# A change to a kernel

A Trainium2 kernel in raw Bass. Each change is traced through the code before it is run; then its result is given, and at the end why.

## The inputs

From the reference program:

~~~python
kernel_name = 'mk_rec_standalone_d1_rec_r8_f9ca40'
~~~

The reference program's inputs, by name, type and shape:

~~~text
r_user_idx: int32 [512]
r_context_idx: int32 [512, 3]
L0_rec_edge_index: int32 [2, 200000]
L0_rec_user_emb: float32 [12500, 32]
L0_rec_service_emb: float32 [6250, 32]
L0_rec_W1: float32 [32, 32]
L0_rec_b1: float32 [32]
L0_rec_W2: float32 [32, 32]
L0_rec_b2: float32 [32]
L0_rec_fc_W: float32 [128, 6250]
L0_rec_fc_b: float32 [6250]
~~~

## The kernel

This version passes the check below. Parts that the changes do not touch are left out, as marked.

~~~python
import concourse.bass as bass
from concourse import mybir
from contextlib import ExitStack
F32 = mybir.dt.float32
F16 = mybir.dt.float16
BF16 = mybir.dt.bfloat16
FP8 = mybir.dt.float8e4
FP8W = mybir.dt.float8e5
I32 = mybir.dt.int32
I16 = mybir.dt.int16
U8 = mybir.dt.uint8
U16 = mybir.dt.uint16
# ... lines 13 to 16 left out
P = 128
D = 32
D3 = 3 * D
N = 6250
NH = -(-N // P)
# ... lines 22 to 27 left out
USED = EC + 1
JH = -(-USED // P)
T = JH * P
# ... lines 31 to 34 left out
BANK = 512
PLO = 7
LEVELS = 16
SUBC = 1 << (LEVELS - PLO)
# ... lines 39 to 44 stand in the diff
SHORT = 12
assert NS == 4 and T - MAIN == P and USED - MAIN <= 1 << SHORT - PLO
GUARD = 1 << 29
K_DCH, K_BLK, K_DST = 21, 15, 7
PAD_KEY = GUARD | 63 << K_DCH | 63 << K_BLK
# ... lines 50 to 58 stand in the diff
GC = 4
SIZES = [1, 2, 2] + [GC] * 11
NG = len(SIZES)
NW = -(-NH // GC)
PAIR = 8
BANKS = 6
# ... lines 65 to 73 stand in the diff
LOAD_PARTS = 4
FC_PART = 1568
UNIT = 2.0 ** -9
# ... lines 77 to 81 left out
SLOT_BYTES = NH * GC * P
# ... lines 83 to 88 left out
def float_of_bits(bits):
    import numpy as np
    return float(np.array([bits], np.int32).view(np.float32)[0])
def sort_plan():
    plan, domain = [], "T"
    for level in range(1, LEVELS + 1):
        for bit in range(level - 1, -1, -1):
            d = "T" if bit < PLO else "J"
            if d != domain:
                plan.append(("turn", level, domain))
# ... lines 99 to 101 left out
def batch_cols(n):
    return n * BCOL, (n + 1) * BCOL if n < NBATCH - 1 else USED
def chunks_of(g):
    return SIZES[g]
def first_chunk(g):
    return sum(SIZES[1:g]) if g else sum(SIZES[1:])
def fetched_before(g):
    return sum(SIZES[:g])
# ... lines 110 to 128 left out
def pairs_before(g):
    return sum(pairs_of(k) for k in range(g))
def gcn_kernel(nc, user_idx, context_idx, edge_index, user_emb, service_emb,
               W1, b1, W2, b2, fc_W, fc_b, out):
# ... lines 133 to 140 stand in the diff
    NCH = [(c, min(BANK, N - c)) for c in range(0, N, BANK)]
    ZC = [(c, min(16, NH - c)) for c in range(0, NH, 16)]
    ctx = ExitStack()
    with ctx:
        def sem(name):
            return ctx.enter_context(nc.semaphore(name))
        def sb(name, shape, dt):
            return ctx.enter_context(nc.sbuf_tensor(name, shape, dt))
        diff = sb("diff", [P, P], F32)
        ident = sb("ident", [P, P], F32)
# ... lines 151 to 160 left out
        chan_i = sb("chan_i", [P, PLO], I32)
        bit_i = sb("bit_i", [P, PLO], I32)
        guard_i = sb("guard_i", [P, 1], I32)
        unit_key = sb("unit_key", [P, NH], F32)
        sign = sb("sign", [P, PLO], F32)
        half2 = sb("half2", [P, 2], F32)
        base2 = sb("base2", [P, NQ2], F32)
        dch_i = sb("dch_i", [P, NH], I32)
        row_i = sb("row_i", [P, 3], I32)
# ... lines 170 to 172 left out
        step_i = sb("step_i", [P, NH], I32)
        wide_i = sb("wide_i", [P, NH], I32)
        same_bf = sb("same_bf", [P, NH], BF16)
        neg_low = sb("neg_low", [P, NH], F32)
        zero_row = sb("zero_row", [1, BANK], BF16)
# ... lines 178 to 180 left out
        deg = sb("deg", [P, NH], F32)
        dis = sb("dis", [P, NH], F32)
        tmp49 = sb("tmp49", [P, NH], F32)
# ... lines 184 to 197 stand in the diff
        xs = sb("xs", [P, 2, GC, D], F32)
        x_T = sb("x_T", [P, P], F32)
        uidx = sb("uidx", [P, BB], I32)
        cidx = sb("cidx", [P, BB, CTX], I32)
        idx_f = sb("idx_f", [P, BB * (CTX + 1)], F32)
        neg_f = sb("neg_f", [P, BB * (CTX + 1)], F32)
        ucl = sb("ucl", [P, BB], I32)
        ccl = sb("ccl", [P, BB * CTX], I32)
        feat = sb("feat", [P, BB, P], F32)
        ARENA = 181888
        arena = sb("arena", [P, ARENA], U8)
        def at(offset, size, dt):
            return arena[:, offset:offset + size].bitcast(dt)
        ADJ0 = 2 * OH_HALF
        adj_at = [ADJ0 + k * SLOT_BYTES for k in range(SLOTS)] + [0, SLOT_BYTES]
        adj8 = [at(o, SLOT_BYTES, FP8).rearrange("p (m c two) -> p m c two", c=P, two=2) for o in adj_at]
        adj16 = [at(o, SLOT_BYTES, U16) for o in adj_at[:SLOTS]]
        src32 = [at(h * OH_HALF, OH_SIDE, I32).rearrange("p (n k i) -> p i k n", k=4, i=8) for h in range(2)]
        dst32 = [at(h * OH_HALF + OH_SIDE, OH_SIDE, I32).rearrange("p (k i n) -> p i k n", k=4, i=8) for h in range(2)]
# ... lines 217 to 220 left out
        o = ADJ0 + SLOTS * SLOT_BYTES
# ... lines 222 to 224 left out
        code = at(o, NT * 4, I32)
        o += NT * 4
        mid_s, top_s, place_s, mid_d, top_d, place_d = (at(o + k * NT * 4, NT * 4, I32) for k in range(6))
# ... lines 228 to 236 left out
        X0_AT = ARENA - NH * D * 4
        X0 = at(X0_AT, NH * D * 4, F32).rearrange("p (h f) -> p h f", f=D)
        assert PARTS0 + 2 * PART_B <= X0_AT
        TB = T * 4
        SAME0 = adj_at[2]
        same = at(SAME0, JH * (P - MULT) * 4, F32).rearrange("p (j t) -> p j t", t=P - MULT)
        follow = at(SAME0 + TB, JH * MULT * 4, F32).rearrange("p (j k) -> p j k", k=MULT)
        same2 = at(SAME0 + TB + JH * MULT * 4, JH * MULT * 4, F32).rearrange("p (j k) -> p j k", k=MULT)
# ... lines 245 to 268 stand in the diff
        def wide(k):
            return at(k * GT * 4, GT * 4, F32)
        def wide3(k):
            return wide(k).rearrange("p (h f) -> p h f", f=D)
        g_lo, g_hi, g_src = wide(0), wide(1), wide(2).bitcast(I32)
        g_int = [wide(k).bitcast(I32) for k in (3, 4)]
# ... lines 275 to 281 left out
        g_stage = at(o, U * 4, I32)
        o += U * 4
        g_zero = arena[0:1, o:o + BANK * 4].bitcast(F32)
        E0 = ADJ0 + SLOTS * SLOT_BYTES
        OUT_W = [2 * BANK] * 5 + [N - 10 * BANK]
        OUT_AT = [sum(OUT_W[:k]) for k in range(len(OUT_W))]
# ... lines 288 to 291 left out
        pp = [ctx.enter_context(nc.psum_tensor(f"pp{k}", [P, 2 * BANK], F32)) for k in range(3)]
        psY = ctx.enter_context(nc.psum_tensor("psY", [P, BANK], F32))
        psX = ctx.enter_context(nc.psum_tensor("psX", [P, BANK], F32))
        ps = [pp[k // 2][:, k % 2 * BANK:(k % 2 + 1) * BANK] for k in range(4)]
        bank = lambda n: pp[n % BANKS // 2][:, n % 2 * BANK:(n % 2 + 1) * BANK]
        psT = psX[:, 200:200 + P]
        psZ = psX[:, 336:336 + P]
        ident_set, floats_set, bits_set = map(sem, ("ident_set", "floats_set", "bits_set"))
        dst_in, src_in, nodes_in, weights_in, heads_in, fc_in = map(sem, ("dst_in", "src_in", "nodes_in", "weights_in", "heads_in", "fc_in"))
        edges_set, consts, chain, sorted_to, front_sorted, turned, moved = map(sem, ("edges_set", "consts", "chain", "sorted_to", "front_sorted", "turned", "moved"))
# ... lines 302 to 307 stand in the diff
        clipped, masked, picked, fields, made1, hot_ready = map(sem, ("clipped", "masked", "picked", "fields", "made1", "hot_ready"))
        filled, evicted, y_done, y_set, x_set, x_turned, x_copied, z_done, x_done = map(sem, ("filled", "evicted", "y_done", "y_set", "x_set", "x_turned", "x_copied", "z_done", "x_done"))
        blocks_zero, w1_turned, w1_copied, w1_done, w1_set = map(sem, ("blocks_zero", "w1_turned", "w1_copied", "w1_done", "w1_set"))
        spilled = [sem(f"spilled{k}") for k in range(SLOTS)]
        loaded = [sem(f"loaded{k}") for k in range(5)]
        y2_done, y2_read, table_ready = map(sem, ("y2_done", "y2_read", "table_ready"))
        table_out = [sem(f"table_out{k}") for k in range(4)]
        rows_in = [sem(f"rows_in{b}") for b in range(BB)]
        feat_T, feat_copied, fc_mm, fc_read = map(sem, ("feat_T", "feat_copied", "fc_mm", "fc_read"))
        stored = [sem(f"stored{k}") for k in range(4)]
        g_edges, g_set, g_parted, g_x_ready, g_table, g_staged, g_stage_free = map(sem, ("g_edges", "g_set", "g_parted", "g_x_ready", "g_table", "g_staged", "g_stage_free"))
        g_slot_free, g_spread_ready, g_mm, g_summed, g_x_set, g_turned, g_added, g_turn, g_wide = map(sem, ("g_slot_free", "g_spread_ready", "g_mm", "g_summed", "g_x_set", "g_turned", "g_added", "g_turn", "g_wide"))
        g_copied, g_z, g_chain = map(sem, ("g_copied", "g_z", "g_chain"))
        g_rows_in = [sem(f"g_rows_in{k}") for k in range(U)]
        def walk(on_stage, on_turn):
            stages = turns = 0
            for n, step in enumerate(PLAN):
                if step[0] == "stage":
                    on_stage(step, n % 2, stages, turns)
                    stages += 1
                else:
                    on_turn(step, n % 2, stages, turns)
                    turns += 1
            return stages, turns
        skip = lambda *a: None
        STAGES, TURNS = walk(skip, skip)
        sorted_rows = keys[len(PLAN) % 2]
        rows = sorted_rows.rearrange("p (j t) -> p j t", t=P)
        TURN_STAGES = []
        walk(skip, lambda step, cur, stages, turns: TURN_STAGES.append(stages))
        cols_of = lambda level: T if level <= SHORT else MAIN
        pieces_of = lambda level: [(q, c, w) for q, (c, w) in enumerate(CHUNKS) if c < cols_of(level)]
        PIECES = [0]
        walk(skip, lambda step, cur, stages, turns: PIECES.append(PIECES[-1] + len(pieces_of(step[1]))))
        halves_of = lambda level, left: left == "T" or level == LEVELS or 1 << level - PLO < P
        SHORT_DONE = SHORT * (SHORT + 1) // 2
        LAST_TURN, DONE_TURN = TURNS - 1, TURNS - 2
        HIST_END = DONE_TURN - 2
        def share_of(total, turn_weight, stages, turns):
            end = TURN_STAGES[HIST_END] + turn_weight * HIST_END
            return min(total, -(-total * (stages + turn_weight * turns) // end))
        def units_by(stages, turns):
            early = min(EARLY_UNITS, -(-EARLY_UNITS * stages // EARLY_BY))
            return early + -(-(NBATCH * UNITS - EARLY_UNITS) * min(turns, HIST_END + 1) // (HIST_END + 1))
        def words_by(stages, turns):
            first = TURN_STAGES[0]
            if stages <= first:
                return -(-EARLY_WORDS * stages // first)
# ... lines 356 to 371 stand in the diff
        KEPT = [g % SLOTS for g in ORDER[:SLOTS]] + [3, 4]
        place2 = [KEPT[i % 5] for i in range(NG)]
        NSPILL = NG - 3
        def adj_tile(slot, n):
            return adj8[slot][:, n // 2, :, n % 2]
        def write_out(eng, mine):
            out_v = out.rearrange("(p b) n -> p b n", b=BB)
            for n in range(mine, BB * len(OUT_W), 2):
                b, j = divmod(n, len(OUT_W))
                eng.wait_ge(fc_read, b * len(NCH) + sum(1 for c, w in NCH if c < OUT_AT[j] + OUT_W[j]))
# ... lines 382 to 384 left out
        def _(sp):
            for row, tile, landed in ((1, dst_i, dst_in), (0, src_i, src_in)):
# ... lines 387 to 389 left out
                sp.dma_start(tile[0:SIDE, USED:WIDE], edge_index[row, MAIN * P:EC * P].rearrange("(p t) -> p t", t=P)).then_inc(landed, 16)
# ... lines 391 to 397 left out
                sp.dma_start(W1b[k * D:(k + 1) * D, k * D:(k + 1) * D], W1).then_inc(weights_in, 16)
                sp.dma_start(W2b[k * D:(k + 1) * D, k * D:(k + 1) * D], W2).then_inc(weights_in, 16)
            sp.dma_start(bias[:, 0, :], b1[None, :].to_broadcast((P, D))).then_inc(weights_in, 16)
# ... lines 401 to 415 stand in the diff
            for g in range(NSPILL):
                for k in range(SPILL_PARTS):
# ... lines 418 to 459 left out
        def _(pool):
            def iota(tile, pattern, base, mult):
                return nc.gpsimd.iota(tile, pattern=pattern, base=base, channel_multiplier=mult,
                                      allow_small_or_imprecise_dtypes=True)
            iota(iota_lo[:], [[1, P]], 0, 0)
            iota(chan_i[:], [[0, PLO]], 0, 1)
            iota(dch_i[:], [[1, NH]], 0, 0)
# ... lines 467 to 472 stand in the diff
            ins.then_inc(pads_zero, 1)
            pool.wait_ge(clamped, 1)
            for b in range(BB):
# ... lines 476 to 482 stand in the diff
                    k, _ = ring_at(g, dd)
                    if g >= 2 and dd == 0:
# ... lines 485 to 487 left out
                    for q in range(NQ2):
                        nc.gpsimd.indirect_dma_start(gath[:, k, q, :], None, ordered,
# ... lines 490 to 511 left out
        def _(act):
# ... lines 513 to 516 left out
            for j in range(4):
                ins = nc.scalar.activation(high4[:, j, :], high_i[:, 0:USED], ACT.Identity, bias=neg_place[:, j:j + 1])
# ... lines 519 to 521 left out
            def copy_turned(r):
                w = min(4, NW - 4 * r)
                act.wait_ge(w1_turned, r + 1)
                nc.scalar.copy(X_T[:, 0:w * P], pp[2][:, 0:w * P]).then_inc(w1_copied, 1)
            def copy_rows(r):
                c = min(4 * GC, NH - 4 * GC * r) * D
                act.wait_ge(w1_done, r + 1)
                nc.scalar.copy(X0[:, 4 * GC * r:4 * GC * r + c // D, :].rearrange("p h f -> p (h f)"), pp[2][:, BANK:BANK + c]).then_inc(w1_set, 1)
            def steps(upto):
                while issued[0] < upto:
                    n, u = divmod(issued[0], WORDS)
                    r, late = divmod(issued[0] - W1_FROM, W1_EVERY)
                    if 0 <= r < 4 and late == 0:
                        copy_turned(r)
                    if 0 <= r < 4 and late == W1_EVERY // 2:
                        copy_rows(r)
                    c0, c1 = batch_cols(n)
                    if u == 0 and n >= BUFS:
                        act.wait_ge(batch_used, n - BUFS + 1)
                    ins = nc.scalar.activation(cols8[n % BUFS][:, 4 * u:4 * u + 4, 0:c1 - c0], high4[:, :, c0:c1], ACT.Sign,
                                               bias=neg_word[:, u:u + 1], saturate=False)
                    if u == WORDS - 1:
# ... lines 544 to 550 stand in the diff
                h = 1 << (level - 1 - PLO if left == "T" else PLO - 1)
                for q, c, w in pieces_of(level):
                    act.wait_ge(turned, PIECES[turns] + q + 1)
                    upper = lambda tile: tile.rearrange("p (q two h) -> p q two h", two=2, h=h)[:, :, 1, :]
                    if left == "T" or level == LEVELS or level == SHORT and c == MAIN:
# ... lines 556 to 564 left out
                if turns == DONE_TURN:
                    act.wait_ge(counted, 1)
                    nc.scalar.copy(sums_s[:], psY[:, 0:NS * ROWS]).then_inc(sums_set, 1)
# ... lines 568 to 585 left out
            def set_y(g):
# ... lines 587 to 590 left out
                nc.scalar.copy(y_s[:, g % 2, 0:w], psY[:, 0:w]).then_inc(y_set, 1)
# ... lines 592 to 599 left out
                    relative(g, dd)
            for g in range(NG):
                if g >= SLOTS:
# ... lines 603 to 609 stand in the diff
                    m0, m1 = n0 // 2, -(-n1 // 2)
                    act.wait_ge(filled, gp + 1)
                    nc.scalar.mul(adj16[g % SLOTS][:, m0 * P:m1 * P], bank(gp)[:, 0:(m1 - m0) * P], PAIR_SCALE).then_inc(evicted, 1)
# ... lines 613 to 640 left out
        def _(dve):
            n_chain = [0]
            def link(ins):
                n_chain[0] += 1
                ins.then_inc(chain, 1)
                dve.wait_ge(chain, n_chain[0])
            V = nc.vector
            V.memset(src_i[:, EC:WIDE], -P)
            V.memset(X0[:, FULL, :], 0.0)
            V.memset(dst_i[:, EC:WIDE], -P).then_inc(edges_set, 1)
# ... lines 651 to 654 left out
            V.tensor_scalar(neg_word[:], iota_lo[:, 0:HW], -4.0, 0.5, ALU.mult, ALU.add)
            V.tensor_scalar(neg_place[:], iota_lo[:, 0:4], -1.0, None, ALU.mult)
            link(V.tensor_scalar(diff[:], iota_lo[:], chan[:], None, ALU.subtract))
            V.tensor_scalar(ident[:], diff[:], 0.0, None, ALU.is_equal)
            V.tensor_scalar(guard_i[:], bit_i[:, 0:1], 31, GUARD, ALU.logical_shift_left, ALU.bitwise_or).then_inc(ident_set, 1)
            link(V.tensor_scalar(sign[:], bit_i[:], -2.0, 1.0, ALU.mult, ALU.add))
            def block_constants():
                V.tensor_scalar(identb[:], diff[:], 0.0, UNIT, ALU.is_equal, ALU.mult)
                V.tensor_scalar(above[:], diff[:], 0.0, None, ALU.is_gt)
                V.tensor_scalar(same_block[:], diff[:], 64.0, None, ALU.is_equal)
                V.tensor_scalar(half2[:, 1:2], chan[:], 64.0, None, ALU.is_ge)
                V.tensor_scalar(half2[:, 0:1], chan[:], 64.0, None, ALU.is_lt)
                V.tensor_scalar(row_i[:, 0:1], chan_i[:, 0:1], 63, K_BLK, ALU.bitwise_and, ALU.logical_shift_left)
                V.tensor_scalar(step_i[:], dch_i[:], 23 - K_DCH, None, ALU.arith_shift_right)
                link(V.tensor_scalar(dch_i[:], dch_i[:], K_DCH, None, ALU.logical_shift_left))
                V.tensor_scalar(dch_i[:], dch_i[:], GUARD, None, ALU.bitwise_or)
                V.tensor_scalar(wide_i[:], step_i[:], 1.0, 54.0, ALU.mult, ALU.add)
# ... lines 672 to 678 stand in the diff
                V.tensor_tensor(prefix[:], prefix[:], same_block[:], ALU.subtract)
                link(V.tensor_tensor(same_block[:], same_block[:], ident[:], ALU.add))
                V.scalar_tensor_tensor(out=same_block[:], in0=diff[:], scalar=-64.0, in1=same_block[:], op0=ALU.is_equal, op1=ALU.add)
                V.tensor_tensor(low_key[:], low_key[:], unit_key[:], ALU.subtract).then_inc(low_set, 1)
            def glue_matrices():
                V.tensor_scalar(next_less[:], diff[:, 0:HIGH - 2], -1.0, None, ALU.is_equal)
                V.tensor_scalar(row_i[:, 0:1], chan_i[:, 0:1], 3, 3, ALU.bitwise_and, ALU.logical_shift_left)
                V.tensor_scalar(row_i[:, 1:2], chan_i[:, 0:1], 2, 7, ALU.arith_shift_right, ALU.bitwise_and)
                link(V.tensor_scalar(row_i[:, 2:3], chan_i[:, 0:1], 96, None, ALU.bitwise_and))
                link(V.tensor_tensor(row_f[:, 0:1], row_i[:, 0:1], row_i[:, 1:2], ALU.add))
                link(V.tensor_scalar(row_f[:, 0:1], row_f[:, 0:1], -1.0, 15.5, ALU.mult, ALU.add))
                link(V.tensor_scalar(row_f[:, 0:1], row_f[:, 0:1], sign[:, 5:6], 15.5, ALU.mult, ALU.add))
                link(V.tensor_tensor(row_f[:, 1:2], row_f[:, 0:1], row_i[:, 2:3], ALU.add))
                link(V.tensor_scalar(of_row[:], iota_lo[:], row_f[:, 1:2], None, ALU.subtract))
                V.tensor_scalar(to_low[:, 1, :], of_row[:], 64.0, 0.25, ALU.is_equal, ALU.mult)
                V.tensor_scalar(to_block[:, 0, :], of_row[:], -64.0, 0.25, ALU.is_equal, ALU.mult)
                link(V.tensor_scalar(of_row[:], of_row[:], 0.0, 0.25, ALU.is_equal, ALU.mult))
                V.tensor_scalar(to_low[:, 0, :], of_row[:], half2[:, 0:1], None, ALU.mult)
                link(V.tensor_scalar(to_block[:, 1, :], of_row[:], half2[:, 1:2], None, ALU.mult))
                link(V.tensor_tensor(next_less[:], ident[:, 0:HIGH - 2], next_less[:], ALU.subtract))
            block_constants()
            glue_matrices()
            k0 = keys[0].bitcast(I32)
            pad = float_of_bits(PAD_KEY)
            def codes(side, node, up):
                step, way_up = half_c[:, 0:USED], one_s[:, 0:USED]
                link(V.tensor_scalar(step, node[:, 0:USED], up, 63 << 23, ALU.logical_shift_left, ALU.bitwise_and))
                V.tensor_scalar(way_up, step, float(127 - 32 << 23), None, ALU.add)
                link(V.tensor_scalar(step, step, -1.0, float(127 + 31 << 23), ALU.mult, ALU.add))
                for half, word in enumerate((step, way_up)):
                    ins = V.tensor_scalar(bit4[:, 2 * side + half, 0:USED], word.bitcast(F32), 0.25, None, ALU.subtract)
                link(ins)
            dve.wait_ge(dst_in, 96)
            V.tensor_scalar(high_i[:, 0:USED], dst_i[:, 0:USED], 6, None, ALU.arith_shift_right).then_inc(codes_set, 1)
            codes(0, dst_i, 23)
            V.tensor_scalar(mid_c, dst_i, P - 1, K_DST, ALU.bitwise_and, ALU.logical_shift_left)
            V.tensor_scalar(place_c, dst_i, K_DCH - 7, 63 << K_DCH, ALU.logical_shift_left, ALU.bitwise_and)
            dve.wait_ge(src_in, 96)
            link(V.tensor_scalar(one_s, src_i, K_BLK - 7, 63 << K_BLK, ALU.logical_shift_left, ALU.bitwise_and))
            V.scalar_tensor_tensor(out=mid_c, in0=src_i, scalar=P - 1, in1=mid_c, op0=ALU.bitwise_and, op1=ALU.bitwise_or)
            link(V.tensor_tensor(place_c, place_c, one_s, ALU.bitwise_or))
            for to, a, b in ((0, 0, MAIN), (MAIN, USED, WIDE)):
                ins = V.scalar_tensor_tensor(out=k0[:, to:to + b - a], in0=mid_c[:, a:b], scalar=guard_i[:, 0:1], in1=place_c[:, a:b],
                                             op0=ALU.bitwise_xor, op1=ALU.bitwise_or)
            ins.then_inc(sorted_to, 1)
            dve.wait_ge(sorted_to, 1)
            codes(1, src_i, 23 - PLO)
            issued = [0]
            def histogram(upto):
                while issued[0] < upto:
                    n, u = divmod(issued[0], UNITS)
# ... lines 730 to 737 stand in the diff
                        ins.then_inc(words_ready, 1)
                    issued[0] += 1
            def exchange(o_low, o_high, low, high, turned_sign, low_sign=None):
                if low_sign is not None:
                    V.scalar_tensor_tensor(out=o_low, in0=low, scalar=low_sign, in1=high, op0=ALU.mult, op1=ALU.min)
                    return V.scalar_tensor_tensor(out=o_high, in0=low, scalar=low_sign, in1=high, op0=ALU.mult, op1=ALU.max)
                if turned_sign:
                    V.scalar_tensor_tensor(out=o_low, in0=high, scalar=-1.0, in1=low, op0=ALU.mult, op1=ALU.min)
                    return V.scalar_tensor_tensor(out=o_high, in0=high, scalar=-1.0, in1=low, op0=ALU.mult, op1=ALU.max)
                V.tensor_tensor(o_low, low, high, ALU.min)
                return V.tensor_tensor(o_high, low, high, ALU.max)
            def clamp_indices():
                dve.wait_ge(heads_in, 32)
                for lo, cnt, src, dst, size in ((0, BB, uidx[:], ucl[:], USERS), (BB, BB * CTX, cidx[:].rearrange("p b c -> p (b c)"), ccl[:], N)):
                    f, g = idx_f[:, lo:lo + cnt], neg_f[:, lo:lo + cnt]
                    link(V.tensor_copy(f, src))
                    link(V.tensor_scalar(g, f, 0.0, float(size), ALU.is_lt, ALU.mult))
                    link(V.tensor_tensor(f, f, g, ALU.add))
                    link(V.tensor_scalar(f, f, 0.0, float(size - 1), ALU.max, ALU.min))
                    link(V.tensor_copy(dst, f))
                dve.sem_inc(clamped, 1)
            def glue(part):
                if part == 0:
                    dve.wait_ge(glue_out, 1)
                    V.tensor_copy(column_diff[:].rearrange("p s b -> p (s b)"), psX[0:ROWS, 0:NS * (HIGH - 2)]).then_inc(glue_in, 1)
                elif part == 1:
                    dve.wait_ge(glue_out, 2)
                    link(V.tensor_scalar(deg[:], psX[:, 0:NH], 1.0, None, ALU.add))
                    V.reciprocal(tmp49[:], deg[:]).then_inc(root_in, 1)
                    V.tensor_copy(count_T[:], psX[:, 64:64 + 64 * NQ2].rearrange("p (q c) -> p q c", c=64)[:, :, 0:NH])
                    V.tensor_scalar(minus_T[:], psX[:, 64:64 + NH], -1.0, None, ALU.mult).then_inc(glue_in, 1)
                elif part == 2:
                    dve.wait_ge(glue_out, 3)
                    link(V.tensor_scalar(once[:], psX[:, 192:192 + NH], float(P), None, ALU.is_gt))
                    V.tensor_reduce(flags[:, 0:1], once[:], axis=AX.X, op=ALU.max)
                    V.tensor_copy(row_sum[:], psX[0:NH, 50:50 + 2 * NQ2].rearrange("p (s o) -> p s o", o=1).to_broadcast((NH, 2 * NQ2, 64))).then_inc(glue_in, 1)
                elif part == 3:
                    dve.wait_ge(glue_out, 4)
                    V.tensor_tensor(window[:], psX[:, 64:64 + 64 * NQ2].rearrange("p (q c) -> p q c", c=64)[:, :, 0:NH],
                                    base2[:].rearrange("p (q o) -> p q o", o=1).to_broadcast((P, NQ2, NH)), ALU.add).then_inc(windows, 1)
                    dve.wait_ge(root_out, 1)
                    link(V.tensor_tensor(step49[:], dis[:], dis[:], ALU.mult))
                    link(V.tensor_tensor(step49[:], step49[:], deg[:], ALU.mult))
                    link(V.tensor_scalar(step49[:], step49[:], -0.5, 1.5, ALU.mult, ALU.add))
# ... lines 782 to 788 stand in the diff
                s, t = keys[cur], keys[1 - cur]
                dve.wait_ge(sorted_to, stages + 1)
                h = 1 << (bit if domain == "T" else bit - PLO)
                neg = mirror and domain == "J"
                way = slice(None, None, -1) if mirror else slice(None)
                def columns(c0, c1, direct=False, low_sign=None):
                    sv = s[:, c0:c1].rearrange("p (q two h) -> p q two h", two=2, h=h)
                    tv = t[:, c0:c1].rearrange("p (q two h) -> p q two h", two=2, h=h)
                    lv = pp[c0 // FRONT][:, c0 % FRONT:c0 % FRONT + c1 - c0].rearrange("p (q two h) -> p q two h", two=2, h=h) if direct else sv
                    return exchange(tv[:, :, 0, :], tv[:, :, 1, way], lv[:, :, 0, :], sv[:, :, 1, way], neg, low_sign)
                if stages == SHORT_DONE and t is not sorted_rows:
                    V.tensor_copy(sorted_rows[:, MAIN:T], t[:, MAIN:T])
                end = cols_of(level)
                to_turn = turns < TURNS and stages + 1 == TURN_STAGES[turns]
                from_turn = turns and stages == TURN_STAGES[turns - 1]
                if to_turn or from_turn:
                    if from_turn:
                        dve.wait_ge(moved, PIECES[turns - 1] + FRONT // BANK)
                    direct = from_turn and halves_of(level, "J" if domain == "T" else "T")
                    signed = direct and domain == "T" and level < LEVELS
# ... lines 809 to 812 left out
                    if from_turn:
                        dve.wait_ge(moved, PIECES[turns])
                    if signed and level == SHORT:
                        columns(FRONT, MAIN, direct, low_sign)
                        ins = columns(MAIN, T, direct)
                    else:
                        ins = columns(FRONT, end, direct, low_sign)
                else:
# ... lines 821 to 827 stand in the diff
                    clamp_indices()
                if turns == LAST_TURN:
                    V.tensor_copy(same_bf[:], same_block[:, 0:NH])
                    dve.wait_ge(batch_used, NBATCH)
                    V.memset(follow, 0.0)
                    dve.wait_ge(w1_set, 4)
                    dve.wait_ge(dis_ready, 1)
                    V.scalar_tensor_tensor(out=X0, in0=X0, scalar=1 / UNIT, in1=dis_w(0, NH), op0=ALU.mult, op1=ALU.mult).then_inc(rest_ready, 1)
            walk(on_stage, on_turn)
            def less_part(k):
                dve.wait_ge(part_out, k)
                V.tensor_tensor(X0, X0, parts[0][:, :, k - 1, :], ALU.subtract).then_inc(rest_ready, 1)
            def flag_rows():
# ... lines 841 to 848 stand in the diff
            less_part(1)
# ... lines 850 to 855 stand in the diff
                dve.wait_ge(clipped, fetched_before(g + 1))
                if g >= 2:
                    dve.wait_ge(picked, fetched_before(g - 1))
                V.tensor_scalar(mk16[:, k0:k0 + w, :, :].rearrange("p k q t -> p (k q t)"), gath[:, k0:k0 + w, :, :].rearrange("p k q t -> p (k q t)"),
                                0.0, 32768.0, ALU.max, ALU.min).then_inc(masked, 1)
            def group_fields(g):
# ... lines 862 to 874 left out
                link(V.tensor_scalar(top2, m, 28, 7, ALU.arith_shift_right, ALU.bitwise_and))
                for where, within in ((place, mid), (place2, mid2)):
                    ins = V.scalar_tensor_tensor(out=where, in0=where, scalar=float(ONE_BITS), in1=within, op0=ALU.add, op1=ALU.add)
                link(ins)
                for side, (rank, where) in enumerate(((top, place), (top2, place2))):
                    for v in range(4):
                        ins = V.scalar_tensor_tensor(out=bit32[:, 4 * side + v, 0:nt], in0=rank, scalar=float(v + 2 * side), in1=where.bitcast(F32),
                                                     op0=ALU.is_equal, op1=ALU.mult)
# ... lines 883 to 902 left out
            def post_sum(g):
# ... lines 904 to 907 left out
                nodes_one(x, g, link).then_inc(x_set, 1)
# ... lines 909 to 915 left out
            def post_split(g):
                dve.wait_ge(z_done, g + 1)
                split_z(g, link, xs[:, g % 2, 0:chunks_of(g), :]).then_inc(x_done, 1)
# ... lines 919 to 948 left out
            def to_table(i, g, x, joined):
                w = chunks_of(g)
                joined(V.tensor_tensor(x, x, dis_w(first_chunk(g), w), ALU.mult))
                V.tensor_tensor(x, x, bias[:, 1:2, :].to_broadcast((P, w, D)), ALU.add).then_inc(table_ready, 1)
            with dve.If(is_bad == 0):
                for i, g in enumerate(ORDER):
# ... lines 955 to 958 left out
                    V.tensor_reduce(x, thirds_of(pp[i % 3], chunks_of(g)), axis=AX.X, op=ALU.add).then_inc(y2_read, 1)
                    dve.wait_ge(y2_read, i + 1)
                    to_table(i, g, x, link)
            with dve.Else():
# ... lines 963 to 980 left out
                for layer in range(2):
                    p = parts[layer]
                    V.tensor_tensor(g_x, p[:, :, 1, :], p[:, :, 2, :], ALU.add).then_inc(g_added, 1)
                    dve.wait_ge(g_added, layer + 1)
                    joined(V.tensor_tensor(g_x, g_x, p[:, :, 0, :], ALU.add))
                    V.tensor_scalar(g_x, g_x, UNIT, None, ALU.mult).then_inc(g_x_ready, 1)
                    with dve.Fori(0, TURNS_G) as i:
                        for j in range(U):
# ... lines 989 to 992 left out
                            V.scalar_tensor_tensor(out=g_spread[j % 2], in0=g_hi_wide, scalar=g_hi[:, bass.ds(i * U + j, 1)], in1=spread,
                                                   op0=ALU.is_equal, op1=ALU.mult).then_inc(g_spread_ready, 1)
# ... lines 995 to 1024 left out
            for b in range(BB):
                for c, w in NCH:
# ... lines 1027 to 1033 left out
                    V.tensor_tensor(res[:, u % 4, c - OUT_AT[j]:c - OUT_AT[j] + w], bank(n)[:, 0:w], fcb[:, c:c + w], ALU.add).then_inc(fc_read, 1)
                    n += 1
        @block.tensor
        def _(pe):
# ... lines 1038 to 1042 left out
            for r in range(4):
# ... lines 1044 to 1052 left out
                if r:
                    pe.wait_ge(w1_set, r)
# ... lines 1055 to 1075 left out
            def on_turn(step, cur, stages, turns):
# ... lines 1077 to 1081 left out
                for q, c, w in pieces_of(step[1]):
                    if c == 0:
                        pe.wait_ge(front_sorted, turns + 1)
                    elif c == FRONT:
                        pe.wait_ge(sorted_to, stages + 1)
                    if turns:
                        pe.wait_ge(moved, PIECES[turns - 1] + q + 1)
                    for b in range(w // P):
                        ins = nc.tensor.transpose(ps[q][:, b * P:(b + 1) * P], src[:, c + b * P:c + (b + 1) * P], ident[:])
                    ins.then_inc(turned, 1)
                if turns == DONE_TURN:
                    pe.wait_ge(sums_set, 1)
                    for s in range(NS):
                        ins = MM(psX[0:ROWS, (HIGH - 2) * s:(HIGH - 2) * (s + 1)], sums_s[:, ROWS * s:ROWS * (s + 1)], next_less[:], start=True, stop=True)
# ... lines 1096 to 1098 left out
                    for s in range(NS):
                        for k in range(2):
                            MM(psX[:, 0:NH], to_low[0:ROWS, k, :], halves[:, s, k, :], start=(s == 0 and k == 0), stop=(s == NS - 1 and k == 1))
# ... lines 1102 to 1108 left out
                    for q in range(NQ2):
                        MM(psX[0:NH, 50 + 2 * q:52 + 2 * q], count_T[:, q, :], half2[:], start=True, stop=True)
# ... lines 1111 to 1114 left out
                    for q in range(NQ2):
                        o = psX[:, 64 + 64 * q:64 + 64 * q + NH]
                        MM(o, prefix[:], count_T[:, q, :], start=True, stop=False)
                        if q:
                            MM(o, same_block[:], minus_T[:], start=False, stop=False)
# ... lines 1120 to 1125 stand in the diff
                pe.wait_ge(masked, g + 1)
                if dd == 0 and g:
                    pe.wait_ge(fields, g)
# ... lines 1129 to 1165 left out
            def turn_x(g):
# ... lines 1167 to 1170 left out
                nc.tensor.transpose(psT[0:w, :], xs[:, g % 2, 0:chunks_of(g), :].rearrange("p h f -> p (h f)"), ident[:]).then_inc(x_turned, 1)
# ... lines 1172 to 1222 left out
            with pe.Else():
# ... lines 1224 to 1226 left out
                for layer in range(2):
# ... lines 1228 to 1243 left out
                    if layer == 0:
                        for g in range(NG):
                            w = chunks_of(g) * D
                            pe.wait_ge(g_x_set, g + 1)
                            nc.tensor.transpose(psT[0:w, :], xs[:, 0, 0:chunks_of(g), :].rearrange("p h f -> p (h f)"), ident[:]).then_inc(g_turned, 1)
# ... lines 1249 to 1251 left out
            def turn_features(b):
                pe.wait_ge(rows_in[b], 16 * CTX)
                nc.tensor.transpose(psY[:, b % 2 * P:(b % 2 + 1) * P], feat[:, b, :], ident[:]).then_inc(feat_T, 1)
# ... lines 1255 to 1284 left out
~~~

## The check

Each version is built for the chip and then run in the instruction-level simulator with its race detector on. The run must end, and the outputs must be finite and agree with the reference within bounds. A version can fail by a data race, a semaphore race, a deadlock, NaN or inf, wrong values, a read of memory that it has not written, or a refusal by the build. The simulator fills memory that was never written with NaN and refuses most reads of bytes that still belong to an earlier tile. The race detector takes semaphore waits and drains, with what follows from them, as order. Queue order serves between TensorE's matmuls and transposes, except in the row-tile case below; on another engine it does not order a compute instruction's write after an earlier compute instruction's read, whatever the distance. It also counts as data races, when nothing orders them, two engines on one PSUM bank and 32-partition quadrant, reads included; two matmuls from different row tiles of one tiling mode into one bank and quadrant; and two Pool instructions in which different Q7 cores both read or both write the same 16 partitions, the cores being counted from each operand's start partition. A wait on an engine's compute instruction covers its earlier compute instructions. Most reads of SBUF or PSUM bytes last written under another tensor's name are refused, padding included.

## Change 1, to the kernel above

~~~diff
--- before.py
+++ after.py
@@ -39,6 +39,9 @@
 NS = -(-T // SUBC)
 NQ2 = NS // 2
 FRONT = 2 * SUBC
+GAP = P
+SPAN = SUBC * P + GAP
+LAST_SPAN = (T - (NS - 1) * SUBC) * P
 MAIN = USED // P * P
 SIDE = EC - MAIN
 WIDE = USED + P
@@ -50,9 +53,9 @@
 MULT = 4
 LOW, HIGH, HW = 64, 100, 25
 ROWS = 128
-BCOL = 130
+BCOL = 195
 NBATCH = USED // BCOL
-BUFS = 3
+BUFS = 2
 BMAX = USED - (NBATCH - 1) * BCOL
 UNITS = 8
 WORDS = HW
@@ -65,9 +68,9 @@
 SLOTS = 3
 RING = 2 * GC
 PACE = (-14, -8, -2, 4)
-EARLY_WORDS, WORDS_BY = 92, 105
-W1_FROM, W1_EVERY = 14, 6
-EARLY_UNITS, EARLY_BY = 2 * UNITS, 20
+EARLY_WORDS, WORDS_BY = 2 * WORDS, 105
+W1_FROM, W1_EVERY = 9, 4
+EARLY_UNITS, EARLY_BY = UNITS, 20
 FIRST_PACE = {3: (1, 3, 5, 7), 4: (9, 13, 17, 21)}
 LAG = 3
 SPILL_PARTS = 4
@@ -133,8 +136,8 @@
     table = nc.dram_tensor("context_table", (NP, D), F32).ap()
     spill = nc.dram_tensor("adjacency_spill", (NG, P, SLOT_BYTES), U8).ap()
     messages = nc.dram_tensor("message_table", (NP, D), F32).ap()
-    ordered = nc.dram_tensor("ordered_keys", (T * P, 1), F32).ap()
-    flag_table = nc.dram_tensor("flag_table", (P, 3), F32).ap()
+    ordered = nc.dram_tensor("ordered_keys", ((NS - 1) * SPAN + LAST_SPAN, 1), F32).ap()
+    flag_table = nc.dram_tensor("flag_table", (P, 4), F32).ap()
     PLAN = sort_plan()
     CHUNKS = [(c, min(BANK, T - c)) for c in range(0, T, BANK)]
     NQ = len(CHUNKS)
@@ -184,14 +187,14 @@
         once = sb("once", [P, NH], F32)
         step49 = sb("step49", [P, NH], F32)
         sums_s = sb("sums_s", [P, NS * ROWS], F32)
-        flag_row = sums_s[0:1, 0:3 * P]
+        flag_row = sums_s[0:1, 0:4 * P]
         column_diff = sb("column_diff", [ROWS, NS, HIGH - 2], F32)
         next_less = sb("next_less", [P, HIGH - 2], F32)
         count_T = sb("count_T", [P, NQ2, NH], F32)
         minus_T = sb("minus_T", [P, NH], F32)
         row_sum = sb("row_sum", [NH, 2 * NQ2, 64], F32)
         window = sb("window", [P, NQ2, NH], I32)
-        flags = sb("flags", [P, 3], F32)
+        flags = sb("flags", [P, 4], F32)
         bad = sb("bad", [1, 1], I32)
         worst = sb("worst", [1, 1], F32)
         y_s = sb("y_s", [P, 2, GC * D3], F32)
@@ -245,24 +248,27 @@
         KEYS0 = -(-(SAME0 + TB + 2 * JH * MULT * 4) // 64) * 64
         keys = [at(KEYS0 + k * TB, TB, F32) for k in range(2)]
         FREE = KEYS0 + 2 * TB
-        assert FREE <= SAME0 + SLOT_BYTES
+        NEXT_B = MULT * (P - 1) * 4
+        same3, tails = (at(FREE + k * NEXT_B, NEXT_B, F32)[0:JH, :].rearrange("p (k q) -> p k q", k=MULT) for k in range(2))
+        assert FREE + 2 * NEXT_B <= SAME0 + SLOT_BYTES
         bit4 = at(0, 4 * TB, U32).rearrange("p (k n) -> p k n", k=4)
         o = 4 * TB
         HIGH4_B = 4 * USED * 2
         high4 = at(o, HIGH4_B, BF16).rearrange("p (j n) -> p j n", j=4)
         o += HIGH4_B
         ROWS_B, COLS_B = ROWS * BMAX, P * BMAX
-        rows_at, cols_at = [o, FREE, FREE + ROWS_B + COLS_B], [o + ROWS_B, FREE + ROWS_B, o + ROWS_B + COLS_B]
-        assert o + ROWS_B + 2 * COLS_B + 2 * WIDE * 4 <= KEYS0 and FREE + 2 * ROWS_B + COLS_B <= X0_AT
-        X_T = at(rows_at[BUFS - 1], BANK * 4, F32)
+        rows_at, cols_at = [o, FREE], [o + ROWS_B, FREE + ROWS_B]
+        SPARE = o + ROWS_B + COLS_B
+        assert SPARE + 2 * WIDE * 4 + BANK * 4 <= KEYS0 and FREE + ROWS_B + COLS_B <= X0_AT
+        X_T = at(SPARE + 2 * WIDE * 4, BANK * 4, F32)
         rows32 = [at(k, ROWS_B, I32).rearrange("p (k i n) -> p i k n", k=4, n=BMAX) for k in rows_at]
         rows8 = [at(k, ROWS_B, FP8).rearrange("p (w n j) -> p w n j", n=BMAX, j=4) for k in rows_at]
         cols8 = [at(k, COLS_B, FP8).rearrange("p (c n) -> p c n", n=BMAX) for k in cols_at]
         cols_pad = [at(k + HIGH * BMAX, (P - HIGH) * BMAX, I32) for k in cols_at]
-        high_i = at(cols_at[2], TB, I32)
+        high_i = at(cols_at[1], TB, I32)
         WB = WIDE * 4
         dst_i, src_i = (at(rows_at[0] + k * WB, WB, I32) for k in range(2))
-        place_c, half_c = (at(cols_at[2] + COLS_B + k * WB, WB, I32) for k in range(2))
+        place_c, half_c = (at(SPARE + k * WB, WB, I32) for k in range(2))
         mid_c, one_s = (at(rows_at[1] + k * WB, WB, I32) for k in range(2))
         assert 2 * WB <= ROWS_B
         assert TB <= HIGH * BMAX
@@ -302,6 +308,8 @@
         codes_set, places_set, pads_zero, words_ready, steps_ready, batch_used = map(sem, ("codes_set", "places_set", "pads_zero", "words_ready", "steps_ready", "batch_used"))
         counted, sums_set, glue_in, glue_out, root_in, root_out, dis_ready, windows = map(sem, ("counted", "sums_set", "glue_in", "glue_out", "root_in", "root_out", "dis_ready", "windows"))
         rest_ready, part_out, clamped, users_in = map(sem, ("rest_ready", "part_out", "clamped", "users_in"))
+        gap_set, gap_out = map(sem, ("gap_set", "gap_out"))
+        ends_turned = sem("ends_turned")
         ordered_out, follow_in, flags_set, flags_sum, bad_set = map(sem, ("ordered_out", "follow_in", "flags_set", "flags_sum", "bad_set"))
         gat = [sem(f"gat{k}") for k in range(RING)]
         low_set = sem("low_set")
@@ -356,16 +364,21 @@
             return min(NBATCH * WORDS, EARLY_WORDS + -(-(NBATCH * WORDS - EARLY_WORDS) * (stages - first) // (WORDS_BY - first)))
         AHEAD = 7
         tiles_by = []
+        def room_at(turn):
+            counted_then = tiles_by[turn] if 0 <= turn < len(tiles_by) else 0
+            return BUFS + sum(batch_cols(n)[1] <= counted_then for n in range(NBATCH))
+        def units_ready(stages, turns):
+            return min(units_by(stages, turns), UNITS * room_at(min(turns, DONE_TURN + 1) - 1))
+        def words_ready_by(stages, turns):
+            return min(words_by(stages, turns), WORDS * room_at(min(turns, DONE_TURN)))
         for k in range(DONE_TURN + 1):
             early = TURN_STAGES[k] - AHEAD
             n = sum(t <= early for t in TURN_STAGES[:k])
-            ready = min(units_by(early, n) // UNITS, words_by(early, max(n - 1, 0)) // WORDS)
-            fit = tiles_by[-1] + 15 * (TURN_STAGES[k] - TURN_STAGES[k - 1]) + 20 if k else BCOL
+            ready = min(units_ready(early, n) // UNITS, words_ready_by(early, max(n - 1, 0)) // WORDS)
+            fit = tiles_by[-1] + 22 * (TURN_STAGES[k] - TURN_STAGES[k - 1]) + 20 if k else BCOL
             tiles_by.append(min(fit, batch_cols(ready - 1)[1] if ready else 0))
         assert tiles_by[-1] == USED
-        for k in range(DONE_TURN + 1):
-            n = max(-(-units_by(TURN_STAGES[k], k + 1) // UNITS), -(-words_by(TURN_STAGES[k], k) // WORDS)) - 1
-            assert n < BUFS or tiles_by[k] >= batch_cols(n - BUFS)[1], (k, n)
+        assert units_ready(TURN_STAGES[HIST_END], HIST_END + 1) == NBATCH * UNITS and words_ready_by(TURN_STAGES[DONE_TURN], DONE_TURN) == NBATCH * WORDS
         def dis_w(c, w):
             return dis[:, c:c + w].rearrange("p (h o) -> p h o", o=1).to_broadcast((P, w, D))
         ORDER = list(range(NG - SLOTS, NG)) + list(range(NG - SLOTS - 1, -1, -1))
@@ -401,15 +414,21 @@
             sp.dma_start(bias[:, 1, :], b2[None, :].to_broadcast((P, D))).then_inc(weights_in, 16)
             sp.dma_start(uidx[:], user_idx.rearrange("(p b) -> p b", p=P)).then_inc(heads_in, 16)
             sp.dma_start(cidx[:], context_idx.rearrange("(p b) c -> p b c", p=P)).then_inc(heads_in, 16)
+            sp.wait_ge(gap_set, 1)
+            between = ordered[0:(NS - 1) * SPAN, :].rearrange("(s e) o -> s (e o)", e=SPAN)[:, SUBC * P:SPAN]
+            sp.dma_start(between, y_s[0:NS - 1, 0, 0:GAP]).then_inc(gap_out, 16)
             sp.wait_ge(sorted_to, STAGES + 1)
-            for a, b in ((0, 7), (7, JH)):
-                sp.dma_start(ordered[a * P * P:b * P * P, :].rearrange("(j q t) o -> q j (t o)", q=P, t=P), rows[:, a:b, :]).then_inc(ordered_out, 16)
-            sp.wait_ge(ordered_out, 32)
-            runs = ordered[P:JH * P * P, :].rearrange("(r t) o -> r (t o)", t=P)[:, 0:MULT]
-            for j in range(JH):
-                n = P if j < JH - 1 else P - 1
-                sp.dma_start(follow[0:n, j, :], runs[j * P:j * P + n, :]).then_inc(follow_in, 16)
-            sp.wait_ge(flags_set, 2)
+            for s in range(NS):
+                w = min(SUBC, T - s * SUBC)
+                sp.dma_start(ordered[s * SPAN:s * SPAN + w * P, :].rearrange("(j q t) o -> q j (t o)", q=P, t=P),
+                             rows[:, s * SUBC // P:(s * SUBC + w) // P, :]).then_inc(ordered_out, 16)
+            sp.wait_ge(ordered_out, 16 * NS)
+            sp.wait_ge(gap_out, 16)
+            BLOCKS = SUBC // P
+            for j in range(BLOCKS):
+                heads = ordered[0:(NS - 1) * SPAN, :].rearrange("(o s e) x -> o s (e x)", o=1, e=SPAN)[:, :, (j + 1) * P * P:(j + 1) * P * P + MULT]
+                sp.dma_start(follow[P - 1:P, j:JH - 1:BLOCKS, :], heads).then_inc(follow_in, 16)
+            sp.wait_ge(flags_set, 3)
             sp.dma_start(flag_table, flags[:]).then_inc(flags_sum, 16)
             sp.wait_ge(flags_sum, 16)
             sp.dma_start(flag_row, flag_table.rearrange("(o p) k -> o (p k)", o=1)).then_inc(flags_sum, 16)
@@ -467,6 +486,7 @@
             iota(chan[:], [[0, 1]], 0, 1).then_inc(consts, 1)
             nc.gpsimd.memset(W1b[:], 0.0)
             nc.gpsimd.memset(W2b[:], 0.0).then_inc(blocks_zero, 1)
+            nc.gpsimd.memset(y_s[0:NS - 1, 0, 0:GAP], float_of_bits(PAD_KEY)).then_inc(gap_set, 1)
             pool.wait_ge(sorted_to, 2)
             for pad in cols_pad:
                 ins = nc.gpsimd.memset(pad, 0)
@@ -476,7 +496,8 @@
                 nc.gpsimd.indirect_dma_start(feat[:, b, 0:D], None, user_emb,
                     bass.IndirectOffsetOnAxis(ap=ucl[:, b:b + 1], axis=0)).then_inc(users_in, 16)
             pool.wait_ge(windows, 1)
-            pool.wait_ge(ordered_out, 32)
+            pool.wait_ge(gap_out, 16)
+            pool.wait_ge(ordered_out, 16 * NS)
             for g in range(NG):
                 for dd in range(chunks_of(g)):
                     d = first_chunk(g) + dd
@@ -544,7 +565,7 @@
                         ins.then_inc(steps_ready, 1)
                     issued[0] += 1
             def on_turn(step, cur, stages, turns):
-                steps(words_by(stages, turns))
+                steps(words_ready_by(stages, turns))
                 dst = keys[1 - cur]
                 _, level, left = step
                 half = 1 << max(level + 1 - PLO - 1, 0)
@@ -603,7 +624,7 @@
                     act.wait_ge(spilled[g % SLOTS], 16 * SPILL_PARTS * (g // SLOTS))
                     act.wait_ge(y_done, g - SLOTS + 1)
                 if g == 2:
-                    act.wait_ge(flags_set, 2)
+                    act.wait_ge(flags_set, 3)
                 for k in range(pairs_of(g)):
                     gp = pairs_before(g) + k
                     n0, n1 = k * PAIR, min((k + 1) * PAIR, tiles_of(g))
@@ -672,7 +693,7 @@
                 V.tensor_copy(prefix[:, 0:64], above[:, 0:64])
                 V.tensor_scalar(prefix[:, 64:P], above[:, 64:P], half2[:, 1:2], None, ALU.mult)
                 for q in range(NQ2):
-                    V.tensor_scalar(base2[:, q:q + 1], half2[:, 1:2], float(SUBC * P), float(q * 2 * SUBC * P), ALU.mult, ALU.add)
+                    V.tensor_scalar(base2[:, q:q + 1], half2[:, 1:2], float(SPAN), float(q * 2 * SPAN), ALU.mult, ALU.add)
                 link(V.memset(flags[:], 0.0))
                 V.tensor_scalar(unit_key[:].bitcast(I32), wide_i[:], 23, None, ALU.logical_shift_left)
                 V.tensor_tensor(low_key[:].bitcast(I32), dch_i[:], row_i[:, 0:1].to_broadcast((P, NH)), ALU.bitwise_or)
@@ -730,8 +751,6 @@
                     c0, c1 = batch_cols(n)
                     if u == 0 and n >= BUFS:
                         dve.wait_ge(batch_used, n - BUFS + 1)
-                    if u == 0 and n == BUFS - 1:
-                        dve.wait_ge(w1_set, 4)
                     ins = V.tensor_scalar(rows32[n % BUFS][:, u, :, 0:c1 - c0], bit4[:, :, c0:c1].bitcast(I32), abs(6 - u), TWOS,
                                           ALU.logical_shift_left if u <= 6 else ALU.arith_shift_right, ALU.bitwise_and)
                     if u == UNITS - 1:
@@ -782,7 +801,7 @@
                     V.tensor_tensor(dis[:], dis[:], step49[:], ALU.mult).then_inc(dis_ready, 1)
             GLUE_AT = {TURN_STAGES[DONE_TURN] + d: part for part, d in enumerate((2, 4, 6, 8))}
             def on_stage(step, cur, stages, turns):
-                histogram(units_by(stages, turns))
+                histogram(units_ready(stages, turns))
                 if stages in GLUE_AT:
                     glue(GLUE_AT[stages])
                 _, level, bit, mirror, domain = step
@@ -821,7 +840,7 @@
                     ins = columns(0, end)
                 ins.then_inc(sorted_to, 1)
             def on_turn(step, cur, stages, turns):
-                histogram(units_by(stages, turns + 1))
+                histogram(units_ready(stages, turns + 1))
                 if turns == HIST_END + 1:
                     dve.wait_ge(weights_in, 16 * (2 * GC + 2))
                     V.tensor_scalar(W2b[:], W2b[:], 1 / UNIT, None, ALU.mult)
@@ -841,8 +860,15 @@
                 link(V.tensor_tensor(same, rows[:, :, MULT:P], rows[:, :, 0:P - MULT], ALU.is_equal))
                 V.scalar_tensor_tensor(out=same, in0=rows[:, :, MULT:P], scalar=pad, in1=same, op0=ALU.is_lt, op1=ALU.mult,
                                        accum_out=flags[:, 1:2]).then_inc(flags_set, 1)
+            def flag_neighbours():
+                dve.wait_ge(ends_turned, 1)
+                first, last = (pp[2][0:JH, k * BANK:k * BANK + MULT * P].rearrange("p (k q) -> p k q", q=P) for k in range(2))
+                link(V.tensor_copy(tails, last[:, :, 0:P - 1]))
+                link(V.tensor_tensor(same3, tails, first[:, :, 1:P], ALU.is_equal))
+                V.scalar_tensor_tensor(out=same3, in0=first[:, :, 1:P], scalar=pad, in1=same3, op0=ALU.is_lt, op1=ALU.mult,
+                                       accum_out=flags[0:JH, 3:4]).then_inc(flags_set, 1)
             def flag_ends():
-                dve.wait_ge(follow_in, 16 * JH)
+                dve.wait_ge(follow_in, 16 * (SUBC // P))
                 link(V.tensor_tensor(same2, rows[:, :, P - MULT:P], follow, ALU.is_equal))
                 V.scalar_tensor_tensor(out=same2, in0=follow, scalar=pad, in1=same2, op0=ALU.is_lt, op1=ALU.mult,
                                        accum_out=flags[:, 2:3]).then_inc(flags_set, 1)
@@ -850,6 +876,7 @@
             dve.wait_ge(sorted_to, STAGES + 1)
             flag_rows()
             less_part(2)
+            flag_neighbours()
             def group_masks(g):
                 w = chunks_of(g)
                 k0, _ = ring_at(g, 0)
@@ -1120,6 +1147,11 @@
                         ins = MM(o, row_sum[:, 2 * q:2 * q + 2, :].rearrange("p s c -> p (s c)"), above[0:NH, 0:NH], start=False, stop=True)
                     ins.then_inc(glue_out, 1)
             walk(skip, on_turn)
+            pe.wait_ge(sorted_to, STAGES + 1)
+            for k in range(MULT):
+                nc.tensor.transpose(pp[2][0:JH, k * P:(k + 1) * P], rows[:, :, k], ident[:])
+                ins = nc.tensor.transpose(pp[2][0:JH, BANK + k * P:BANK + (k + 1) * P], rows[:, :, P - MULT + k], ident[:])
+            ins.then_inc(ends_turned, 1)
             def pick(g, dd):
                 c = chunks_of(g)
                 k, _ = ring_at(g, dd)
~~~

### Trace

1. Hunks in order.
 - Constants: GAP, SPAN, LAST_SPAN. BCOL 195, BUFS 2, new paces for words, units and W1.
 - DRAM `ordered` gains gaps; `flag_table`, `flags` and `flag_row` widen from 3 to 4 columns.
 - Arena: `same3`/`tails` at FREE; two row/col buffers; X_T, place_c and half_c from SPARE; high_i in cols_at[1].
 - New semaphores gap_set, gap_out, ends_turned.
 - Histogram schedule: `room_at`, `units_ready`, `words_ready_by`, new asserts.
 - SP: gap DMA, four section DMAs, four `follow` DMAs, flags_set 3. Pool: memset of y_s, two waits. ACT: words_ready_by, flags_set 3.
 - DVE: base2 by SPAN, a w1_set wait removed, `flag_neighbours`, follow_in 64. PE: eight transposes into pp[2].

2. Sizes. The printed asserts (NS 4, T − MAIN = 128, USED − MAIN ≤ 32) give T = 1664, JH = 13, MAIN = 1536. The EC line is left out; about 200000 edges would give USED = 1563, which is assumed below. Then NBATCH = 8 and BMAX = 1563 − 7·195 = 198. ROWS_B = COLS_B = 25344. 25344/4/4/198 = 8, so rows32 splits evenly; HIGH·BMAX = 19800 and 28·198 = 5544 are both divisible by 4.

3. Does the arena fit? TB = 6656, HIGH4_B = 12504, so o = 39128. SPARE = 39128 + 50688 = 89816. The new bound is 89816 + 13528 + 2048 = 105392 ≤ KEYS0. The old assert guarantees only 39128 + 3·17024 + 13528 = 103728. KEYS0 = 2·OH_HALF + 2·25088 + 7072 rounded to 64. The OH_SIDE line is left out; src32 splits it into 32·n words, and if n is a multiple of GC·NQ2 = 8, the smallest n the old assert permits is 96. That gives 2·OH_HALF = 49152 and KEYS0 = 106432, slack 1040. The second new bound, FREE + 50688 ≤ X0_AT = 175616, asks less than the old assert, which guarantees FREE + 3·17024 = FREE + 51072 ≤ X0_AT. The slot assert is 7072 + up to 63 + 13312 + 4064 = 24511 at most ≤ 25088. It fits, on an inferred OH_SIDE.

4. Do the new asserts on `tiles_by` hold? TURN_STAGES = 28, 29, 36, 38, 45, 48, 55, 59, 66, 71, 78, 84, 91, 98, 105, 113, 120, 129; DONE_TURN = 16, HIST_END = 14.
 - k=0: early 21, units 8, words 38, ready 1, tiles 195.
 - k=2: early 29, n 2, units 16, words 52, ready 2, fit 369.
 - k=8: early 59, n 8, units 38, words 111, ready 4, fit 585 + 154 + 20 = 759.
 - k=13: early 91, n 13, units min(57, 56) = 56, words 173, ready 6, tiles 1170.
 - k=14: units 61, words 187, ready 7, fit 1344.
 - k=15: room_at(14) = 2 + 6 = 8, ready 8, fit 1540.
 - k=16: fit 1714, capped at USED.

 So tiles_by[-1] = 1563. units_ready(105, 15) = min(64, 64); words_ready_by(120, 16) = 200. Both asserts hold.

5. Can two buffers deadlock? Batch n on DVE and ACT waits `batch_used, n - BUFS + 1`. A DVE stage after turn t−1 asks only for room left by tiles_by[t−1], and on_turn t for tiles_by[t]. PE's turn t consumes only batches ready at an earlier stage count, so their units and words are inside what DVE and ACT issue by that turn, in batch order. Each batch b needs only b−2 consumed. PE's transposes themselves wait for `front_sorted`, `sorted_to` and `moved` of earlier work, and stand behind that turn's histogram matmuls in PE's queue. No cycle follows.

6. W1 pace. copy_turned runs at words 9, 13, 17, 21 and copy_rows at 11, 15, 19, 23, all in batch 0, which waits for no buffer. PE's W1 loop stands before its walk, and ACT reaches word 50 in turn 0. It completes.

7. The removed `dve.wait_ge(w1_set, 4)` protected X_T inside a row buffer. X_T is now 103344..105392, outside both buffer sets, place_c/half_c and the keys. `same` covers it later, but is written after LAST_TURN, where DVE still waits `w1_set, 4`. Closed.

8. Is high_i in cols_at[1] overwritten too early? It spans 6656 bytes, below the pad at 19800. ACT reads it for high4, then writes batch 1 there. The Trainium skill calls ScalarE's queue strict FIFO, but the checker wants a wait; lines 519-521 are left out. The same relation existed with batch 2, and high4 itself is consumed by ACT before batch 1, so a completion wait between is needed already for batch 0. mid_c/one_s in rows_at[1] end at linked DVE operations before batch 1.

9. Gap data. Pool writes y_s[0:3, 0, 0:128], then gap_set; SP waits it and writes the three gaps at s·65664 + 65536. Could ACT's set_y(0) overwrite y_s under that DMA? Its y_done follows adjacency picks, which wait `masked`, which follows `clipped` on gathered rows, which Pool issues after `gap_out, 16`. The step inside set_y is left out, but y_done frees adjacency slots, so it follows evictions. Ordered.

10. Section DMAs: s=0..2 move columns of four blocks, s=3 one block (w = 128). Extents are 65536, 65536, 65536, 16384; the tensor has 3·65664 + 16384. base2 steps by 65664, matching. Pool waits 16·4 = 64.

11. `follow`: for j=0..3 the target is [127, j:12:4], shape [1, 3, 4]; the source is offset (j+1)·16384 in three sections. For j=3 it reads 65536..65540, the pad gap, after gap_out and ordered_out. Other rows hold the DVE memset's zeros, written before the final sorted_to that SP waits. Zero never equals a key carrying GUARD, so no false flag. 4 DMAs give 64, the awaited value.

12. PE transposes. rows[:, :, k] is [128, 13], out [13, 128], fp32, four per bank: banks 4 and 5 filled with 512 columns. Who read pp[2] earlier? Only ACT's copy_turned/copy_rows in the printed lines; DVE waits `w1_set, 4` before the last sorted_to, and PE waits STAGES + 1. Turns use pp[0] and pp[1] only.

13. Does PE refill pp[2] while DVE reads? Any pick waits `masked`, and group_masks comes after flag_neighbours on DVE; a wait there covers the earlier reads. Closed.

14. flag_neighbours operands: tails is copied to SBUF so each operation has one PSUM input, which the Trainium skill requires of VectorE. `first[:, :, 1:P]` against tails q=0..126 is distance four, together with row 127 from follow. Links separate the dependent steps. same3/tails overlay rows_at[1], free since `batch_used, NBATCH`; slot 2 is evicted only after flags_set 3. Those three increments come from DVE in order.

15. flag_row is 512 words, exactly sums_s's width, and PE's reads of sums_s are long finished. flags is zeroed in all 4 columns, so column 3 outside rows 0..12 reads zero.

16. Weighing: the arena assert carries an inferred size, and the riskiest access is DVE's read of pp[2], closed by `pe.wait_ge(masked, g + 1)`. No fault followed from any step; a pass is forecast.

Verdict before the run: it passes the check (chance of passing: 80 in 100).

### Result

The version passed the check. It also gave the right result on a Trainium2 chip.

## Why change 1 passed

A near version was refused by the build:

~~~text
AssertionError: tensor_tensor: in0 and in1 cannot both be in PSUM; an instruction reads at most one non-scalar input from PSUM (copy one to SBUF first)
  line 1298, in kernel: gcn_kernel(nc, *args)
  line 646, in gcn_kernel: @block.vector
  line 863, in _: flag_neighbours()
  line 851, in flag_neighbours: link(V.tensor_tensor(same3, last[:, :, 0:P - 1], first[:, :, 1:P], ALU.is_equal))
~~~

From that version to this one (the hunks that bear on the fault; 7 others are left out):

~~~diff
--- before.py
+++ after.py
@@ -246,6 +249,7 @@
         keys = [at(KEYS0 + k * TB, TB, F32) for k in range(2)]
         FREE = KEYS0 + 2 * TB
-        same3 = at(FREE, MULT * (P - 1) * 4, F32)[0:JH, :].rearrange("p (k q) -> p k q", k=MULT)
-        assert FREE + MULT * (P - 1) * 4 <= SAME0 + SLOT_BYTES
+        NEXT_B = MULT * (P - 1) * 4
+        same3, tails = (at(FREE + k * NEXT_B, NEXT_B, F32)[0:JH, :].rearrange("p (k q) -> p k q", k=MULT) for k in range(2))
+        assert FREE + 2 * NEXT_B <= SAME0 + SLOT_BYTES
         bit4 = at(0, 4 * TB, U32).rearrange("p (k n) -> p k n", k=4)
         o = 4 * TB
@@ -849,9 +864,10 @@
                 dve.wait_ge(ends_turned, 1)
                 first, last = (pp[2][0:JH, k * BANK:k * BANK + MULT * P].rearrange("p (k q) -> p k q", q=P) for k in range(2))
-                link(V.tensor_tensor(same3, last[:, :, 0:P - 1], first[:, :, 1:P], ALU.is_equal))
+                link(V.tensor_copy(tails, last[:, :, 0:P - 1]))
+                link(V.tensor_tensor(same3, tails, first[:, :, 1:P], ALU.is_equal))
                 V.scalar_tensor_tensor(out=same3, in0=first[:, :, 1:P], scalar=pad, in1=same3, op0=ALU.is_lt, op1=ALU.mult,
                                        accum_out=flags[0:JH, 3:4]).then_inc(flags_set, 1)
             def flag_ends():
-                dve.wait_ge(follow_in, 16)
+                dve.wait_ge(follow_in, 16 * (SUBC // P))
                 link(V.tensor_tensor(same2, rows[:, :, P - MULT:P], follow, ALU.is_equal))
                 V.scalar_tensor_tensor(out=same2, in0=follow, scalar=pad, in1=same2, op0=ALU.is_lt, op1=ALU.mult,
~~~

The easiest place to break was the new `flag_neighbours`, which compares keys that PE has just transposed into PSUM. `first` and `last` are both views of `pp[2]`, one per bank, so a direct comparison would give VectorE two PSUM tensor inputs.

The line that keeps it right is `link(V.tensor_copy(tails, last[:, :, 0:P - 1]))`. It moves one side to SBUF, so `link(V.tensor_tensor(same3, tails, first[:, :, 1:P], ALU.is_equal))` reads one PSUM input and one SBUF input. The following `scalar_tensor_tensor` reads `first` from PSUM and `same3` from SBUF.

The near version wrote `V.tensor_tensor(same3, last[:, :, 0:P - 1], first[:, :, 1:P], ALU.is_equal)`, and the build refused it: "in0 and in1 cannot both be in PSUM". The message states the rule. The Trainium skill's PSUM page states it too, and adds that the chip reads a second PSUM input as zeros without an error; that outcome was not run here.

`tails` takes a second `NEXT_B` bytes behind `same3`, covered by `assert FREE + 2 * NEXT_B <= SAME0 + SLOT_BYTES`.

The other differences, most of them in hunks left out above, play no part in the refusal: the message points at the comparison in `flag_neighbours` alone. In the passing version the order of the gaps in `ordered` and of the sectioned DMAs rests on `gap_set`, `gap_out` and `ordered_out`.

The trace in hindsight. Step 14 decided it: it names `tails` as the copy that leaves one PSUM input per operation, and links as the order between dependent steps.

Step 12 holds. The printed `lv = pp[c0 // FRONT][...]` in `columns` makes DVE read PSUM when `direct` holds, but `FRONT` is 1024 and `c0` stays below 1664, so those reads reach only `pp[0]` and `pp[1]`, as PE's `ps` views do.

Step 2 is false where it says that the three printed asserts "give T = 1664". They leave JH anywhere from 13 to 16. JH = 13 follows from the assumed EC, and the new assert on `FREE + 2 * NEXT_B`, which the build passed, rules out 14 and more.

Steps 2 and 3 assumed EC and OH_SIDE, and steps 8 and 9 leaned on omitted lines in ACT's code. The clean build settles the asserts; the clean run settles those orders for the checker.

To carry over. When a change makes a VectorE instruction compare results that PE left in PSUM, trace each tensor input to its memory: at most one may be in PSUM, and the other needs an SBUF copy, with a wait or an explicit drain before it is read.
